# A change to a kernel

A Trainium2 kernel in raw Bass. Each change is traced through the code before it is run; then its result is given, and at the end why.

## The inputs

From the reference program:

~~~python
kernel_name = 'mk_hybrid_d1_jaxref_r4_18c4ee'
~~~

The reference program's inputs, by name, type and shape:

~~~text
L0_attn_a_x: float32 [16, 512, 256]
L0_attn_a_Wq: float32 [256, 256]
L0_attn_a_Wk: float32 [256, 256]
L0_attn_a_Wv: float32 [256, 256]
L0_attn_a_Wo: float32 [256, 256]
L0_attn_b_Wq: float32 [256, 256]
L0_attn_b_bq: float32 [256]
L0_attn_b_Wk: float32 [256, 256]
L0_attn_b_bk: float32 [256]
L0_attn_b_Wv: float32 [256, 256]
L0_attn_b_bv: float32 [256]
L0_attn_b_Wf: float32 [16, 256]
L0_attn_b_bf: float32 [16]
L0_attn_b_Wo: float32 [256, 256]
L0_attn_b_bo: float32 [256]
L0_ffn_router_w: float32 [64, 256]
L0_ffn_w_gate: float32 [64, 256, 192]
L0_ffn_w_up: float32 [64, 256, 192]
L0_ffn_w_down: float32 [64, 192, 256]
L0_ffn_ws_gate_up: float32 [256, 384]
L0_ffn_ws_down: float32 [192, 256]
~~~

## The kernel

This version passes the check below. Parts that the changes do not touch are left out, as marked.

~~~python
import math
import numpy as np
def wait(eng, sem, value):
    if not isinstance(value, int) or value > 0:
        eng.wait_ge(sem, value)
def passed_by(eng, passed):
    eng.sem_inc(passed, 1)
def walk(eng, total, trip, look_back, stages):
    deepest = max(lag for lag, _ in stages)
    lead = trip * -(-(deepest + look_back) // trip)
    def step(s, k, peeled):
        for lag, stage in stages:
            if not peeled or 0 <= s - lag < total:
                stage(s - lag, (k - lag) % trip)
    for s in range(lead):
        step(s, s % trip, True)
    with eng.Fori(lead // trip, total // trip) as i:
        for k in range(trip):
            step(i * trip + k, k, False)
    for s in range(total, total + deepest):
# ... lines 21 to 26 stand in the diff
    from contextlib import ExitStack
    fp32, bf16 = mybir.dt.float32, mybir.dt.bfloat16
    ALU, ACT = mybir.AluOpType, mybir.ActivationFunctionType
    P, D, H, DK = 128, 256, 16, 16
    TPB, TRIP = 4, 8
    S = TPB * P
    SEQS = 16
    TILES = SEQS * TPB
    HALF = DK // 2
    with ExitStack() as ctx:
        def sb(name, shape, dt=fp32):
            return ctx.enter_context(nc.sbuf_tensor("a1_" + name, shape, dt))
        def pb(name, shape, dt=fp32):
            return ctx.enter_context(nc.psum_tensor("a1_" + name, shape, dt))
        def sem(name):
            return nc.alloc_semaphore("a1_" + name)
# ... lines 43 to 46 left out
        cos = sb("cos", [P, TPB, DK])
        sin = sb("sin", [P, TPB, DK])
        minus_half = sb("minus_half", [P, 1])
        eps = sb("eps", [P, 1])
        xt = sb("xt", [P, TRIP, D])
        stats = sb("stats", [P, 2, 6])
# ... lines 53 to 58 stand in the diff
        rot_sin = sb("rot_sin", [P, 2, 2 * D])
        qk = sb("qk", [P, 2, 2 * D])
        v = sb("v", [P, 2, TPB, D])
        rest = sb("rest", [P, 2, 2 * D])
        parts = sb("parts", [P, 2, 3, 4, S], bf16)
        ps_x = pb("ps_x", [P, 2, P])
        ps_qk = [pb(f"ps_qk{u}", [P, 2 * D]) for u in range(2)]
        ps_v = [pb(f"ps_v{u}", [P, D]) for u in range(2)]
        ps_t = [pb(f"ps_t{u}", [P, 4, P]) for u in range(2)]
        const_in, w_turned, w_copied, setup = sem("const_in"), sem("w_turned"), sem("w_copied"), sem("setup")
        x_loaded = [sem(f"x_loaded{k}") for k in range(TRIP)]
        stats_done, mv_done, ve_done, rstd_done, xn_done = (sem(n) for n in ("stats_done", "mv_done", "ve_done", "rstd_done", "xn_done"))
# ... lines 71 to 80 stand in the diff
                sp.dma_start(w_rows[:, 2 * i:2 * i + 2, :], w.rearrange("(c p) d -> p c d", p=P)).then_inc(const_in, 16)
            sp.dma_start(ident[:], const["ident"]).then_inc(const_in, 16)
            sp.dma_start(cos[:], const["cos"]).then_inc(const_in, 16)
            sp.dma_start(sin[:], const["sin"]).then_inc(const_in, 16)
            def load(n, k):
                j, u = k % TPB, k % 2
                wait(sp, xn_done, n - TRIP + 1)
                sp.dma_start(xt[:, k, :], x_in[bass.ds(n * P, P), :]).then_inc(x_loaded[k], 16)
            def store_v(n, k):
                if k % TPB == TPB - 1:
                    sp.wait_ge(v_copied, n + 1)
                    first = (n - TPB + 1) * P
                    sp.dma_start(dram["v"][bass.ds(first, S), :].rearrange("(t p) d -> p t d", p=P), v[:, k // TPB]).then_inc(v_stored[k // TPB], 16)
            def store_parts(n, k):
                if k % TPB == TPB - 1:
                    sp.wait_ge(high_done, n + 1)
                    sp.wait_ge(mid_done, n + 1)
# ... lines 98 to 107 stand in the diff
            nc.gpsimd.memset(eps[:], 1e-5).then_inc(setup, 1)
            pool.wait_ge(setup, 2)
            def inverse_deviation(n, k):
                j, u = k % TPB, k % 2
                pool.wait_ge(mv_done, n + 1)
                nc.gpsimd.tensor_tensor(var_eps[:, u], mean_var[:, j, 1:2], eps[:], ALU.add).then_inc(ve_done, 1)
                pool.wait_ge(ve_done, n + 1)
                nc.gpsimd.tensor_tensor(rstd[:, j], var_eps[:, u], minus_half[:], ALU.pow).then_inc(rstd_done, 1)
            def split(n, k):
                j, u = k % TPB, k % 2
                pool.wait_ge(mid_done, n + 1)
                nc.gpsimd.tensor_tensor(parts[:, k // TPB, 2, :, j * P:(j + 1) * P], rest[:, u, :].rearrange("p (g t) -> p g t", g=4), parts[:, k // TPB, 1, :, j * P:(j + 1) * P],
                                        ALU.subtract).then_inc(low_done, 1)
# ... lines 121 to 127 left out
        def _(dve):
# ... lines 129 to 134 left out
            def statistics(n, k):
                j, u = k % TPB, k % 2
                dve.wait_ge(x_loaded[k], 16 * (turns(n, k, TRIP) + 1))
                nc.vector.bn_stats(stats[:, u, :], xt[:, k, :]).then_inc(stats_done, 1)
                dve.wait_ge(stats_done, n + 1)
# ... lines 140 to 151 stand in the diff
                    dve.wait_ge(const_in, 16 * 6)
                dve.wait_ge(qk_projected, n + 1)
                wait(dve, qk_done, n - 1)
                heads = ps_qk[u][:].rearrange("p (h d) -> p h d", d=DK)
                turned = rot_sin[:, u, :].rearrange("p (h d) -> p h d", d=DK)
                cos_b = cos[:, j, :].rearrange("p (o d) -> p o d", o=1).to_broadcast([P, 2 * H, DK])
                nc.vector.tensor_tensor(rot_cos[:, u, :].rearrange("p (h d) -> p h d", d=DK), heads, cos_b, ALU.mult)
                for part in range(2):
                    dims = slice(part * HALF, (part + 1) * HALF)
                    sin_b = sin[:, j, dims].rearrange("p (o d) -> p o d", o=1).to_broadcast([P, 2 * H, HALF])
                    last = nc.vector.tensor_tensor(turned[:, :, dims], heads[:, :, 1 - part::2], sin_b, ALU.mult)
                last.then_inc(rot_done, 1)
            def remainder(n, k):
                j, u = k % TPB, k % 2
                dve.wait_ge(high_done, n + 1)
# ... lines 167 to 177 stand in the diff
                wait(act, v_projected, n - 1)
                nc.scalar.activation(xnT[:, u], ps_x[:], ACT.Copy).then_inc(xnT_done, 1)
            def evacuate_v(n, k):
                j, u = k % TPB, k % 2
                act.wait_ge(v_projected, n + 1)
                if j == 0:
                    wait(act, v_stored[k // TPB], 16 * turns(n, k, TRIP))
                nc.scalar.activation(v[:, k // TPB, j, :], ps_v[u][:], ACT.Copy).then_inc(v_copied, 1)
            def high(n, k):
                j, u = k % TPB, k % 2
                act.wait_ge(qk_turned, n + 1)
                if j == 0:
                    wait(act, parts_stored[k // TPB], 16 * turns(n, k, TRIP))
                nc.scalar.activation(parts[:, k // TPB, 0, :, j * P:(j + 1) * P], ps_t[u][:], ACT.Copy).then_inc(high_done, 1)
            def middle(n, k):
# ... lines 193 to 199 stand in the diff
            pe.wait_ge(const_in, 16 * 6)
            for i in range(6):
# ... lines 202 to 206 left out
            def turn_x(n, k):
                j, u = k % TPB, k % 2
                pe.wait_ge(xn_done, n + 1)
# ... lines 210 to 212 left out
                last.then_inc(x_turned, 1)
# ... lines 214 to 232 left out
def attention_mix(nc, dram, x_in, x_out, const):
# ... lines 234 to 238 left out
    P, D, H, DK, S = 128, 256, 16, 16, 512
    SEQS, QT = 16, S // P
    PAIRS = H // 2
    PERIOD = 2 * PAIRS
# ... lines 243 to 252 stand in the diff
    L_ATT, L_OUT, L_STORE = (10, 12), (11, 13), 14
# ... lines 254 to 267 left out
    with ExitStack() as ctx:
        def sb(name, shape, dt=fp32):
            return ctx.enter_context(nc.sbuf_tensor("a2_" + name, shape, dt))
        def pb(name, shape, dt=fp32):
            return ctx.enter_context(nc.psum_tensor("a2_" + name, shape, dt))
        def sem(name):
# ... lines 274 to 281 stand in the diff
        row_max = sb("row_max", [P, 2, QT, 2, 4])
        high = sb("high", [P, QT, 2, 4], bf16)
        high_low = sb("high_low", [P, QT, 2, 2, 4])
        m_parts = sb("m_parts", [2 * HALF, 2, S], bf16)
        probs = sb("probs", [P, 2, 4, QT, S])
        o_sb = sb("o_sb", [P, 2, S])
# ... lines 288 to 297 left out
        first_loaded = [[sem(f"first_loaded{u}{f}") for f in range(2)] for u in range(2)]
# ... lines 299 to 301 left out
        m_loaded = [sem(f"m_loaded{f}") for f in range(2)]
# ... lines 303 to 310 stand in the diff
                self.p, self.u = k % PAIRS, k // PAIRS % 2
            def count(self, per_pair, extra):
                return self.base * PERIOD * per_pair + self.k * per_pair + extra
            def ahead(self, pairs):
                return Pair(self.base, self.k + pairs)
# ... lines 316 to 331 left out
        def walk_pairs(eng, stages, unrolled=1):
# ... lines 333 to 338 left out
            for base in range(unrolled):
                for k in range(PERIOD):
                    step(base, k, True)
            with eng.Fori(unrolled, TOTAL // PERIOD) as base:
                for k in range(PERIOD):
                    step(base, k, False)
            for k in range(deepest):
                step(TOTAL // PERIOD, k, True)
# ... lines 347 to 358 stand in the diff
                wait(sp, m_drained, m_turn("shift", seq.ahead(4 * f + 3 + L_TURN)) + 1)
                for e in range(2):
                    for r in range(2):
                        row, at = SHIFT_ROW[e] + r, e * HALF + r * 4
                        sp.dma_start(qs[u][row:row + 1, f * HALF + e:(f + 1) * HALF:2, :], m_parts[at:at + 4, f, :]).then_inc(m_loaded[f], 16)
            def sequence(seq, b, u, last):
# ... lines 365 to 373 left out
                sp.dma_start(vs[:], x_rows(dram["v"], b)).then_inc(v_loaded, 16)
                if not last:
                    scores_read(before, 1)
                    load_qk(b + 1, 1 - u, 1, range(MAX_SLOTS), first_loaded)
                    load_qk(b + 1, 1 - u, 1, range(MAX_SLOTS, len(Q_PARTS)), rest_loaded)
                load_m(seq, u, 1)
                wait(sp, m_drained, m_turn("out1", before.ahead(-1 + L_OUT[1])) + 1)
# ... lines 381 to 393 stand in the diff
            for b in (SEQS - 2, SEQS - 1):
                sequence(Pair(b // 2, b % 2 * PAIRS), b, b % 2, b == SEQS - 1)
        @block.gpsimd
        def _(pool):
            def heads_of(u):
                return va[u][:].rearrange("p t (h w) -> p t h w", w=VW)
            for u in range(2):
                nc.gpsimd.memset(ks[u][32:64, 1::2, :], -1.0).then_inc(rows_set[u], 1)
                nc.gpsimd.memset(qs[u][32:64, 1::2, :], 0.0).then_inc(rows_set[u], 1)
                nc.gpsimd.memset(ks[u][96:98, 0::2, :], -1.0).then_inc(rows_set[u], 1)
                pool.wait_ge(rows_set[u], 3)
# ... lines 405 to 407 left out
            for u in range(2):
                nc.gpsimd.memset(heads_of(u)[:, :, :, DK:DK + 1], 1.0).then_inc(va_ones, 1)
            pool.wait_ge(va_ones, 2)
            def split(n, step):
# ... lines 412 to 416 left out
                nc.gpsimd.tensor_copy(high[:], row_max[:, group % 2]).then_inc(high_set, 1)
                pool.wait_ge(high_set, quarter(n))
                passed_by(pool, pool_passed)
                nc.gpsimd.tensor_copy(high_low[:, :, :, 0, :], high[:]).then_inc(high_wide, 1)
                pool.wait_ge(high_wide, quarter(n))
                nc.gpsimd.tensor_tensor(high_low[:, :, :, 1, :], row_max[:, group % 2], high_low[:, :, :, 0, :], ALU.subtract).then_inc(low_set, 1)
# ... lines 423 to 435 left out
            def store(q):
                def stage(n, step):
                    if n.p != PAIRS - 1:
                        return
                    pool.wait_ge(m_drained, m_turn(f"out{q}", n.ahead(L_OUT[q])) + 1)
                    row = n.base * (2 * S) + (n.k // PAIRS) * S + q * 2 * P
# ... lines 442 to 449 stand in the diff
                wait(pe, w_copied, i)
# ... lines 451 to 454 left out
            def max_products(t):
# ... lines 456 to 462 stand in the diff
                        rows = slice(ROW[e][0], ROW[e][0] + MAX_SLOTS * DK)
                        last = nc.tensor.matmul(m_bank(name, step)[:, e, :], qs[u][rows, 2 * n.p + e, t * P:(t + 1) * P], ks[u][rows, 2 * n.p + e, :],
# ... lines 465 to 467 left out
            def turn_shift(n, step):
                if n.p % 4 != 3:
                    return
                pe.wait_ge(low_set, n.base * (PERIOD // 4) + n.k // 4 + 1)
                wait(pe, m_drained, m_turn("shift", step) + 1 - M_RING)
# ... lines 473 to 476 left out
            def scores(i):
                def stage(n, step):
                    u, e, t = n.u, i // QT, i % QT
                    if n.p % 4 == 0 and i == 0:
                        f = n.p // 4
                        pe.wait_ge(rest_loaded[u][f], 16 * 4 * (len(Q_PARTS) - MAX_SLOTS) * (n.base + n.k // PERIOD + 1))
                        pe.wait_ge(rows_set[u], 3)
                        pe.wait_ge(m_loaded[f], n.base * 128 + n.k // PAIRS * 64 + 64)
# ... lines 485 to 490 left out
            def mix_values(second):
                def stage(n, step):
                    t = 2 * (n.k % 2) + second
                    group = n.k // 2
                    if t == 0:
                        pe.wait_ge(s_drained, s_turn("score7", n.ahead(1 + L_S)) + 1)
                        wait(pe, o_copied, n.base * (PERIOD // 2) + group)
                        if n.p == 0:
                            pe.wait_ge(va_done, n.base * 2 + n.k // PAIRS + 1)
# ... lines 500 to 505 left out
            def turn_output(n, step):
# ... lines 507 to 509 left out
                pe.wait_ge(o_copied, n.base * (PERIOD // 2) + group + 1)
# ... lines 511 to 545 left out
        def _(dve):
# ... lines 547 to 563 left out
                nc.vector.tensor_copy(m_parts[:, f, :], m_bank("shift", step)[0:2 * HALF, 0, :]).then_inc(m_drained, 1)
            def normalise(n, step):
                if n.p % 2 != 1:
                    return
                group = n.k // 2
                dve.wait_ge(m_filled, m_turn("output", step) + 1)
                heads = m_bank("output", step)[:, 0, :].rearrange("p (t j w) -> p t j w", t=QT, w=VW)
                nc.vector.reciprocal(rden[:, group % 2], heads[:, :, :, DK]).then_inc(rden_done, 1)
                dve.wait_ge(rden_done, n.base * (PERIOD // 2) + group + 1)
                h0 = 4 * (n.p // 2)
                dst = att[:, n.u, :, h0 * DK:(h0 + 4) * DK].rearrange("p t (j d) -> p t j d", d=DK)
                over = rden[:, group % 2].rearrange("p t (j o) -> p t j o", o=1).to_broadcast([P, QT, 4, DK])
                nc.vector.tensor_tensor(dst, heads[:, :, :, 0:DK], over, ALU.mult).then_inc(m_drained, 1)
# ... lines 577 to 616 left out
def moe_front(nc, tag, dram, x_in, x_out, const):
# ... lines 618 to 621 left out
    P, D, T, E, SF, CAP = 128, 256, 8192, 64, 192, 128
    SR = SF - P
    TILES, TPR = T // P, 4
    ROUNDS, S = TILES // TPR, TPR * P
    XB, RB = 3, 4
    OWN, EARLY_BUFFERS, KEPT_BUFFERS = 4, 4, 4
    XT = 10
# ... lines 629 to 631 left out
    slots, slots_f = const["slots"], const["slots_f"]
# ... lines 633 to 639 left out
    with ExitStack() as ctx:
        def sb(name, shape, dt=fp32):
            return ctx.enter_context(nc.sbuf_tensor(f"{tag}f_" + name, shape, dt))
        def pb(name, shape, dt=fp32):
            return ctx.enter_context(nc.psum_tensor(f"{tag}f_" + name, shape, dt))
        def sem(name):
            return nc.alloc_semaphore(f"{tag}f_" + name)
# ... lines 647 to 657 left out
        early, at = const["early"], 0
# ... lines 659 to 666 left out
        mean_var = sb("mean_var", [P, 2, TPR, 2])
        var_eps = sb("var_eps", [P, 2, TPR, 1])
        rstd = sb("rstd", [P, 2, TPR, 1])
        row = in_early("k t d", [RB, TPR, D + E])
        x_turned = const["kept"][:].rearrange("p (r c s) -> p r c s", r=XT, c=2)
# ... lines 672 to 691 left out
        ps_h = [pb(f"ps_h{i}", [P, S]) for i in range(3)]
        ps_d = [pb(f"ps_d{q}", [P, 2, D]) for q in range(2)]
        setup, w_turned, w_copied, pad_stored = (sem(n) for n in ("setup", "w_turned", "w_copied", "pad_stored"))
# ... lines 695 to 701 stand in the diff
             "exp_done", "chosen_done", "picked_done", "total_done", "recip_done", "gate_done", "counted"))
        (reached_done, rise_ready, rise_done, tiles_counted, place_ready, below_done, number_done, empty_done, slots_done) = (sem(n) for n in (
            "reached_done", "rise_ready", "rise_done", "tiles_counted", "place_ready", "below_done", "number_done", "empty_done", "slots_done"))
# ... lines 705 to 711 stand in the diff
            return t[r * S:(r + 1) * S, :].rearrange("(t p) d -> p t d", p=P)
        def in_turn(stages):
# ... lines 714 to 718 left out
        @block.sync
# ... lines 720 to 725 stand in the diff
                sp.dma_start(xr[:, r % 2], rounds_of(x_in, r)).then_inc(xr_loaded[r % 2], 16)
            def store_rows(s):
                sp.wait_ge(gate_done, s + 1)
                sp.dma_start(rounds_of(dram["rows"], s), row[:, s % RB]).then_inc(row_stored[s % RB], 16)
            def store(r):
                sp.wait_ge(added, 2 * (r + 1))
                sp.dma_start(rounds_of(x_out, r), xo[:, r % 2]).then_inc(stored[r % 2], 16)
# ... lines 733 to 735 left out
            sp.dma_start(dram["rows"][T:T + P, :], zeros[:]).then_inc(pad_stored, 16)
            def load_weights(i):
                for to, source in pair_of_weights(const, i, i):
                    sp.dma_start(to, source).then_inc(w_loaded, 16)
            def load_early(i):
                if i == 0:
                    sp.wait_ge(gate_done, ROUNDS)
                    sp.wait_ge(x_was_turned, 2 * ROUNDS)
                    for k in range(RB):
                        sp.wait_ge(row_stored[k], 16 * ROUNDS // RB)
# ... lines 746 to 751 left out
            in_turn([(lambda i: i, lambda i: load(i + XB - 1), ROUNDS - XB + 1), (lambda i: ROUNDS + i, load_weights, OWN),
                     (lambda i: ROUNDS + L_GATE + 1 + i, load_early, EARLY_BUFFERS), (lambda i: shared_at(last_round(i)) + 1, load_kept, KEPT_BUFFERS),
                     (shared_at, load_residual, ROUNDS),
# ... lines 755 to 762 stand in the diff
            nc.gpsimd.memset(eps[:], 1e-5).then_inc(setup, 1)
# ... lines 764 to 773 left out
            def inverse_deviation(s):
# ... lines 775 to 778 left out
                wait(pool, xn_done, TPR * (s - 1))
                nc.gpsimd.tensor_tensor(rstd[:, s % 2], var_eps[:, s % 2], minus_half[:].rearrange("p (t o) -> p t o", o=1).to_broadcast([P, TPR, 1]),
                                        ALU.pow).then_inc(rstd_done, 1)
            def gates(s):
                pool.wait_ge(recip_done, s + 1)
                wait(pool, row_stored[s % RB], 16 * (s // RB))
                nc.gpsimd.tensor_tensor(row[:, s % RB, :, D:], picked[:, s % 2], total[:, s % 2].to_broadcast([P, TPR, E]), ALU.mult).then_inc(gate_done, 1)
            def add(r):
                pool.wait_ge(xr_loaded[r % 2], 16 * (r // 2 + 1))
                for q in range(2):
                    half = xo[:, r % 2, 2 * q:2 * q + 2, :]
                    pool.wait_ge(down_copied, 2 * r + q + 1)
                    nc.gpsimd.tensor_tensor(half, half, xr[:, r % 2, 2 * q:2 * q + 2, :], ALU.add).then_inc(added, 1)
            in_turn([(lambda i: i, inverse_deviation, ROUNDS), (lambda i: i + L_GATE, gates, ROUNDS), (lambda r: shared_at(r) + 1, add, ROUNDS)])
        @block.vector
        def _(dve):
# ... lines 795 to 801 left out
            def statistics(s):
# ... lines 803 to 805 left out
            def aggregate(s):
                wait(dve, rstd_done, s - 1)
                wait(dve, xn_done, TPR * (s - 1))
                for t in range(TPR):
                    dve.wait_ge(stats_done, TPR * s + t + 1)
                    nc.vector.bn_aggr(mean_var[:, s % 2, t, :], stats[:, s % 2, t, :]).then_inc(mv_done, 1)
            def normalise(s):
                dve.wait_ge(rstd_done, s + 1)
                wait(dve, row_stored[s % RB], 16 * (s // RB))
                wait(dve, x_was_turned, 2 * (s - RB + 1))
                for t in range(TPR):
                    nc.vector.tensor_scalar(row[:, s % RB, t, 0:D], x[:, s % XB, t, :], mean_var[:, s % 2, t, 0:1], rstd[:, s % 2, t],
                                            ALU.subtract, ALU.mult).then_inc(xn_done, 1)
# ... lines 819 to 826 left out
            def shift(s):
# ... lines 828 to 841 left out
            def hidden(r):
# ... lines 843 to 845 left out
                nc.vector.tensor_tensor(hT[:, r % 2, 0, :], act_g[:, r % 2, 0, :], ps_h[1][:], ALU.mult).then_inc(h_done, 1)
                dve.wait_ge(silu_done, 2 * r + 2)
                nc.vector.tensor_tensor(hT[0:SR, r % 2, 1, :], act_g[0:SR, r % 2, 1, :], ps_h[2][SR:P, :], ALU.mult).then_inc(h_done, 1)
# ... lines 849 to 868 left out
            nc.vector.scalar_tensor_tensor(number[:], ps_x[:, 0, 0:E], float(P), count[:], ALU.mult, ALU.add).then_inc(number_done, 1)
            dve.wait_ge(number_done, 1)
            nc.vector.tensor_scalar(empty[:], number[:], float(T + P) - 0.5, spare_row[:], ALU.is_gt, ALU.mult).then_inc(empty_done, 1)
# ... lines 872 to 876 left out
        def _(act):
            def keep(q):
                def stage(s):
                    act.wait_ge(x_was_turned, 2 * s + q + 1)
                    wait(act, gated, 3 * (s - XT + 1))
                    nc.scalar.activation(x_turned[:, kept_at(s), :, 2 * q * P:2 * (q + 1) * P], ps_x[:], ACT.Copy).then_inc(x_kept, 1)
# ... lines 883 to 887 left out
            def silu(r):
# ... lines 889 to 891 left out
                act.wait_ge(gated, 3 * r + 3)
                nc.scalar.activation(act_g[0:SR, r % 2, 1, :], ps_h[2][0:SR, :], ACT.Silu).then_inc(silu_done, 1)
            def copy_down(r):
                wait(act, stored[r % 2], 16 * (r // 2))
                for q in range(2):
                    act.wait_ge(down_done, 2 * r + q + 1)
                    nc.scalar.activation(xo[:, r % 2, 2 * q:2 * q + 2, :], ps_d[q][:], ACT.Copy).then_inc(down_copied, 1)
            def copy_rise(k):
# ... lines 900 to 902 left out
            in_turn([(lambda i: i + L_NORM, keep(0), ROUNDS), (lambda i: i + L_NORM, keep(1), ROUNDS), (lambda k: ASSIGN[k], copy_rise, GROUPS),
                     (lambda r: shared_at(r) + 1, copy_down, ROUNDS), (lambda i: i + L_LOGITS, exponential, ROUNDS), (shared_at, silu, ROUNDS)])
        @block.tensor
        def _(pe):
# ... lines 907 to 912 left out
            def turn_x(q):
                def stage(s):
                    pe.wait_ge(xn_done, TPR * s + 2 * q + 2)
# ... lines 916 to 991 left out
def moe_experts(nc, tag, dram, x_out, const):
# ... lines 993 to 997 left out
    P, D, T, E, F = 128, 256, 8192, 64, 192
    PAIRS, C = E // 2, 2
    FH = F // C
    DK, H, VF, TERMS, FAR, NO_EXP = 16, 16, 256 + 16, 3, -1e30, -1e4
    WB, XB, YB, DB = len(const["w_buffers"]), 8, 4, 6
    slots, slots_f = const["slots"], const["slots_f"]
    L_SAME, L_TURN, L_GU, L_TURN_H, L_DOWN, L_SCATTER = 2, 3, 4, 5, 6, 7
    with ExitStack() as ctx:
        def sb(name, shape, dt=fp32):
            return ctx.enter_context(nc.sbuf_tensor(f"{tag}e_" + name, shape, dt))
        def pb(name, shape, dt=fp32):
            return ctx.enter_context(nc.psum_tensor(f"{tag}e_" + name, shape, dt))
        def sem(name):
            return nc.alloc_semaphore(f"{tag}e_" + name)
# ... lines 1012 to 1040 left out
        prepares = tag == "m1"
        b_w = [const["b_w_" + m] for m in "qkov"]
        f_rows = const["b_f_rows"]
        if prepares:
# ... lines 1045 to 1051 stand in the diff
                    if 0 <= s - lag < PAIRS:
                        stage(s - lag)
        @block.sync
        def _(sp):
            for i in range(WB, PAIRS):
                k = i % WB
                sp.wait_ge(y0_ready, i - WB + 1)
                sp.wait_ge(x_turned, 4 + (i - WB) * (PAIRS - 6) // (PAIRS - WB))
                for to, source in pair_of_weights(const, i, k):
                    sp.dma_start(to, source).then_inc(w_loaded[k], 16)
        @block.gpsimd
        def _(pool):
            def gather(j):
                def stage(i):
# ... lines 1066 to 1068 left out
                    pool.indirect_dma_start(xg[:, k, j, :], None, dram["rows"][:, :],
                                            bass.IndirectOffsetOnAxis(slots[:, 2 * i + j:2 * i + j + 1], 0)).then_inc(gathered[k], 16)
# ... lines 1071 to 1076 stand in the diff
            def scatter_second(i):
                pool.wait_ge(slots_1_done, i + 1)
                pool.wait_ge(y1_done, i + 1)
                wait(pool, scattered[1], 16 * i)
                pool.indirect_dma_start(x_out[:, :], bass.IndirectOffsetOnAxis(slots_1[:, i:i + 1], 0), y[:, i % YB, 1, :], None,
# ... lines 1082 to 1086 left out
        def _(pe):
            def spread_first(i):
                wait(pe, same_done, i)
                wait(pe, same_next_done, i - 1)
                nc.tensor.matmul(ps_r[:], slots_f[:, 2 * i:2 * i + 1].to_broadcast([P, P]), ident[:], start=True, stop=True).then_inc(spread_0, 1)
            def turn(i):
# ... lines 1093 to 1097 left out
                last.then_inc(x_turned, 1)
# ... lines 1099 to 1252 left out
def forget_attention(nc, x_in, x_out, const):
# ... lines 1254 to 1258 left out
    P, D, H, DK, B = 128, 256, 16, 16, 8
# ... lines 1260 to 1263 left out
    VF = D + H
    ROWS, HALVES, PAIR = 4, 2, 2
    HOLD = 18
# ... lines 1267 to 1270 left out
    with ExitStack() as ctx:
        def sb(name, shape, dt=fp32):
            return ctx.enter_context(nc.sbuf_tensor("b_" + name, shape, dt))
        def pb(name, shape, dt=fp32):
            return ctx.enter_context(nc.psum_tensor("b_" + name, shape, dt))
        def sem(name):
            return nc.alloc_semaphore("b_" + name)
# ... lines 1278 to 1287 left out
        xt = sb("xt", [P, HOLD, D])
        stats = sb("stats", [P, 2, 6])
        mean_var = sb("mean_var", [P, 4, 2])
        var_eps = sb("var_eps", [P, 2, 1])
        rstd = sb("rstd", [P, 4, 1])
        xn = sb("xn", [P, 4, D])
# ... lines 1294 to 1319 left out
        stored = [sem(f"stored{k}") for k in range(B)]
        (stats_done, mv_done, ve_done, rstd_done, xn_done, x_turned, xnT_done, vf_ready, v_copied, f_copied, p_ready, r_done, e_done, phi_done,
         low_done, abs_done, f_exp_done, f_log_done, log_done, upto_done, sums_ready, decay_done, spread_done, s_ready, weight_done,
         o_ready, o_copied, o_turned, den_done, att_done, att_turned, attT_done, out_ready, added) = (sem(n) for n in (
             "stats_done", "mv_done", "ve_done", "rstd_done", "xn_done", "x_turned", "xnT_done", "vf_ready", "v_copied", "f_copied",
# ... lines 1325 to 1331 stand in the diff
            for s in range(GROUPS + max(lag for lag, _ in stages)):
# ... lines 1333 to 1335 left out
        @block.sync
        def _(sp):
            def load(n):
                wait(sp, added, n - HOLD + 1)
                sp.dma_start(xt[:, n % HOLD, :], group_rows(x_in, n)).then_inc(x_loaded[n % HOLD], 16)
            def store(n):
                sp.wait_ge(added, n + 1)
                sp.dma_start(group_rows(x_out, n), xo[:, n % B, :]).then_inc(stored[n % B], 16)
            in_turn([(0, load), (HOLD - 1, store)])
            for k in range(B):
                sp.wait_ge(stored[k], 16 * GROUPS // B)
        @block.gpsimd
        def _(pool):
# ... lines 1349 to 1351 left out
            def clear_values(n):
                if n < VB:
                    nc.gpsimd.memset(v_aug[:, n, :, DK:DK + 1], 1.0).then_inc(cleared, 1)
                    nc.gpsimd.memset(v_aug[:, n, :, DK + 1:], 0.0).then_inc(cleared, 1)
            def inverse_deviation(n):
                pool.wait_ge(mv_done, n + 1)
                nc.gpsimd.tensor_tensor(var_eps[:, n % 2], mean_var[:, n % 4, 1:2], eps[:], ALU.add).then_inc(ve_done, 1)
                pool.wait_ge(ve_done, n + 1)
                wait(pool, xn_done, n - 3)
                nc.gpsimd.tensor_tensor(rstd[:, n % 4], var_eps[:, n % 2], minus_half[:], ALU.pow).then_inc(rstd_done, 1)
            def log_gates(n):
                pool.wait_ge(log_done, n // SG + 1)
                wait(pool, sums_ready, n - 1)
                nc.gpsimd.tensor_tensor(log_upto[:, n % 2], log_f[:, n // SG % 2, n % SG, :].rearrange("p (h o) -> p h o", o=1).to_broadcast([P, H, STEPS]),
                                        upto[:].rearrange("p (o t) -> p o t", o=1).to_broadcast([P, H, STEPS]), ALU.mult).then_inc(upto_done, 1)
            def expand(r):
                def stage(n):
# ... lines 1369 to 1372 left out
                    nc.gpsimd.tensor_tensor(spread[:, n % 2, heads].rearrange("p h t c -> p (h t) c"),
                                            decay[:, n % 3, heads].rearrange("p h (t o) -> p (h t) o", o=1).to_broadcast([P, 4 * STEPS, COLS]),
                                            own[:].rearrange("p (o t) -> p o t", o=1).to_broadcast([P, 4, P]), ALU.mult).then_inc(spread_done, 1)
# ... lines 1376 to 1379 left out
        def _(dve):
            def statistics(n):
                dve.wait_ge(x_loaded[n % HOLD], 16 * (n // HOLD + 1))
                nc.vector.bn_stats(stats[:, n % 2, :], xt[:, n % HOLD, :]).then_inc(stats_done, 1)
            def aggregate(n):
                dve.wait_ge(stats_done, n + 1)
                wait(dve, xn_done, n - 3)
                nc.vector.bn_aggr(mean_var[:, n % 4, :], stats[:, n % 2, :]).then_inc(mv_done, 1)
            def normalise(n):
                dve.wait_ge(rstd_done, n + 1)
                wait(dve, x_turned, n - 3)
                nc.vector.tensor_scalar(xn[:, n % 4, :], xt[:, n % HOLD, :], mean_var[:, n % 4, 0:1], rstd[:, n % 4],
                                        ALU.subtract, ALU.mult).then_inc(xn_done, 1)
# ... lines 1393 to 1405 left out
            def features(n):
                sg, blk = n // SG, n % SG
                half = blk % HALVES
# ... lines 1409 to 1443 left out
        def _(act):
# ... lines 1445 to 1449 left out
            def evacuate_x(n):
# ... lines 1451 to 1576 left out
def held_constants(nc, ctx, a):
    from concourse import mybir
    fp32 = mybir.dt.float32
    P, D, E, SF, STEPS = 128, 256, 64, 192, 16
    held, ahead = {}, []
    def hold(name, shape):
        held[name] = ctx.enter_context(nc.sbuf_tensor("held_" + name, shape, fp32))
# ... lines 1584 to 1590 left out
    source = a["L0_ffn_ws_gate_up"].rearrange("(c p) (h f) -> p c h f", p=P, h=2)
# ... lines 1592 to 1606 left out
    for name, parts in (("b_vf", "vf"), ("b_o", "o")):
        tile, at = hold(name, [P, sum(a["L0_attn_b_b" + m].shape[0] for m in parts)]), 0
        for m in parts:
            bias = a["L0_attn_b_b" + m]
# ... lines 1611 to 1615 left out
    for name, n in (("b_first_rows", P), ("b_terms", D + STEPS + D)):
        held[name] = ctx.enter_context(nc.sbuf_tensor("held_" + name, [P, n], mybir.dt.bfloat16))
# ... lines 1618 to 1620 left out
def program(nc, a):
# ... lines 1622 to 1624 left out
    P, D, T, E, SEQS, S = 128, 256, 8192, 64, 16, 512
    SPARE, F = P, 192
# ... lines 1627 to 1630 left out
    split = {"parts": scratch("parts", (SEQS, 12, P, S), bf16), "v": scratch("v", (T, D))}
    routed = {"rows": scratch("rows", (T + SPARE, D + E))}
# ... lines 1633 to 1639 stand in the diff
            buffers = []
            for memory, n in ((own, OWN), (early, EARLY), (kept, KEPT)):
                for k in range(n):
# ... lines 1643 to 1663 stand in the diff
def constants():
    P, S, DK, T = 128, 512, 16, 8192
    p = np.arange(P)
    angle = np.arange(S, dtype=np.float32)[:, None] * (1.0 / 10000.0 ** (np.arange(0, DK, 2, dtype=np.float32) / DK)).astype(np.float32)
    by_tile = lambda t: t.reshape(S // P, P, DK).transpose(1, 0, 2)
    item = np.arange(T // P)
# ... lines 1670 to 1700 left out
~~~

## The check

Each version is built for the chip and then run in the instruction-level simulator with its race detector on. The run must end, and the outputs must be finite and agree with the reference within bounds. A version can fail by a data race, a semaphore race, a deadlock, NaN or inf, wrong values, a read of memory that it has not written, or a refusal by the build. The simulator fills memory that was never written with NaN and refuses most reads of bytes that still belong to an earlier tile.

## Change 1, to the kernel above

~~~diff
--- before.py
+++ after.py
@@ -21,6 +21,19 @@
         step(s, s % trip, True)
 def turns(n, k, trip):
     return n // trip if isinstance(n, int) else (n - k) // trip
+Q_PARTS = (0, 0, 1, 1, 0, 2)
+K_PARTS = (0, 1, 0, 1, 2, 0)
+MAX_SLOTS = 3
+ROW = ((0, 16, 32, 48, 64, 80), (64, 80, 96, 0, 16, 32))
+def operands(parts, q, k, b, f, slots):
+    for tile, parts_of, half in ((q, Q_PARTS, 0), (k, K_PARTS, 2)):
+        for slot in slots:
+            src = parts[b, 4 * parts_of[slot] + half + f].rearrange("(g e d) t -> e d g t", e=2, d=16)
+            for e in range(2):
+                row = ROW[e][slot]
+                yield tile[row:row + 16, f * 8 + e:(f + 1) * 8:2, :], src[e]
+def first_operands(parts, q, k, b, f):
+    return operands(parts, q, k, b, f, range(MAX_SLOTS))
 def attention_project(nc, dram, x_in, wq, wk, wv, const, ahead):
     import concourse.bass as bass
     from concourse import mybir
@@ -53,6 +66,7 @@
         mean_var = sb("mean_var", [P, TPB, 2])
         var_eps = sb("var_eps", [P, 2, 1])
         rstd = sb("rstd", [P, TPB, 1])
+        shift = sb("shift", [P, TPB, 1])
         xn = sb("xn", [P, TPB, D])
         xnT = sb("xnT", [P, 2, 2, P])
         rot_cos = sb("rot_cos", [P, 2, 2 * D])
@@ -71,10 +85,10 @@
         x_turned, xnT_done, qk_projected, v_projected, v_copied = (sem(n) for n in ("x_turned", "xnT_done", "qk_projected", "v_projected", "v_copied"))
         rot_done, qk_done, qk_turned, high_done, rest_done, mid_done, low_done = (sem(n) for n in (
             "rot_done", "qk_done", "qk_turned", "high_done", "rest_done", "mid_done", "low_done"))
-        v_stored = [sem(f"v_stored{u}") for u in range(2)]
-        parts_stored = [sem(f"parts_stored{u}") for u in range(2)]
-        dve_passed, ahead_loaded = sem("dve_passed"), sem("ahead_loaded")
-        block = ctx.enter_context(nc.Block())
+        v_stored, parts_stored = const["v_stored"], const["parts_stored"]
+        dve_passed, ahead_loaded, first_in = sem("dve_passed"), sem("ahead_loaded"), sem("first_in")
+        shift_done = sem("shift_done")
+        block = ctx.enter_context(nc.Block(no_gpsimd_drain=True))
         @block.sync
         def _(sp):
             for i, w in enumerate((wq, wk, wv)):
@@ -98,10 +112,13 @@
                     sp.wait_ge(low_done, n + 1)
                     sp.dma_start(dram["parts"][turns(n, k % TPB, TPB)].rearrange("g p t -> p g t"),
                                  parts[:, k // TPB].rearrange("p k g t -> p (k g) t")).then_inc(parts_stored[k // TPB], 16)
-            walk(sp, TILES, TRIP, TRIP, [(0, load), (11, store_v), (14, store_parts)])
-            for s in range(2):
-                sp.wait_ge(v_stored[s], 16 * SEQS // 2)
-                sp.wait_ge(parts_stored[s], 16 * SEQS // 2)
+            def load_first(n, k):
+                if isinstance(n, int) and n in (5, 7):
+                    sp.wait_ge(parts_stored[0], 16)
+                    for to, source in first_operands(dram["parts"], const["first_qs"], const["first_ks"], 0, n // 2 - 2):
+                        sp.dma_start(to, source).then_inc(first_in, 16)
+            walk(sp, TILES, TRIP, TRIP, [(0, load), (11, store_v), (14, store_parts), (14, load_first)])
+            sp.wait_ge(first_in, 16 * 24)
         @block.gpsimd
         def _(pool):
             nc.gpsimd.memset(minus_half[:], -0.5).then_inc(setup, 1)
@@ -140,12 +157,11 @@
                 wait(dve, xn_done, n - 3)
                 passed_by(dve, dve_passed)
                 nc.vector.bn_aggr(mean_var[:, j, :], stats[:, u, :]).then_inc(mv_done, 1)
-            def normalise(n, k):
+            def centre(n, k):
                 j, u = k % TPB, k % 2
                 dve.wait_ge(rstd_done, n + 1)
-                wait(dve, x_turned, n - 3)
-                nc.vector.tensor_scalar(xn[:, j, :], xt[:, k, :], mean_var[:, j, 0:1], rstd[:, j],
-                                        ALU.subtract, ALU.mult).then_inc(xn_done, 1)
+                wait(dve, xn_done, n - 3)
+                nc.vector.tensor_scalar(shift[:, j], mean_var[:, j, 0:1], rstd[:, j], -1.0, ALU.mult, ALU.mult).then_inc(shift_done, 1)
             def rotate(n, k):
                 j, u = k % TPB, k % 2
                 if j == 0 and isinstance(n, int) and n == 0:
@@ -167,11 +183,16 @@
                 wait(dve, low_done, n - 1)
                 nc.vector.tensor_tensor(rest[:, u, :].rearrange("p (g t) -> p g t", g=4), ps_t[u][:], parts[:, k // TPB, 0, :, j * P:(j + 1) * P],
                                         ALU.subtract).then_inc(rest_done, 1)
-            walk(dve, TILES, TRIP, TRIP, [(0, statistics), (4, rotate), (6, remainder), (1, normalise)])
+            walk(dve, TILES, TRIP, TRIP, [(0, statistics), (4, rotate), (6, remainder), (1, centre)])
         @block.scalar
         def _(act):
             for held, source in ahead:
                 act.dma_start(held, source).then_inc(ahead_loaded, 16)
+            def normalise(n, k):
+                j, u = k % TPB, k % 2
+                act.wait_ge(shift_done, n + 1)
+                wait(act, x_turned, n - 3)
+                nc.scalar.activation(xn[:, j, :], xt[:, k, :], ACT.Identity, bias=shift[:, j], scale=rstd[:, j]).then_inc(xn_done, 1)
             def evacuate_x(n, k):
                 j, u = k % TPB, k % 2
                 act.wait_ge(x_turned, n + 1)
@@ -193,7 +214,7 @@
                 j, u = k % TPB, k % 2
                 act.wait_ge(rest_done, n + 1)
                 nc.scalar.activation(parts[:, k // TPB, 1, :, j * P:(j + 1) * P], rest[:, u, :].rearrange("p (g t) -> p g t", g=4), ACT.Copy).then_inc(mid_done, 1)
-            walk(act, TILES, TRIP, TRIP, [(7, middle), (2, evacuate_x), (3, evacuate_v), (5, high)])
+            walk(act, TILES, TRIP, TRIP, [(1, normalise), (7, middle), (2, evacuate_x), (3, evacuate_v), (5, high)])
             act.wait_ge(ahead_loaded, 16 * len(ahead))
         @block.tensor
         def _(pe):
@@ -243,10 +264,6 @@
     TOTAL = SEQS * PAIRS
     HALF = H // 2
     VW = 2 * DK
-    Q_PARTS = (0, 0, 1, 1, 0, 2)
-    K_PARTS = (0, 1, 0, 1, 2, 0)
-    MAX_SLOTS = 3
-    ROW = ((0, 16, 32, 48, 64, 80), (64, 80, 96, 0, 16, 32))
     SHIFT_ROW = (96, 48)
     K_ALL = (98, 112)
     L_TURN, L_S, L_MIX, L_OCOPY, L_OTURN = 1, 6, 8, 9, 10
@@ -274,8 +291,8 @@
             return nc.alloc_semaphore("a2_" + name)
         woT = sb("woT", [P, 2, D])
         ident, wo_rows = const["ident_sb"], const["wo_rows"]
-        qs = [sb(f"qs{u}", [P, H, S], bf16) for u in range(2)]
-        ks = [sb(f"ks{u}", [P, H, S], bf16) for u in range(2)]
+        qs = [const["first_qs"], sb("qs1", [P, H, S], bf16)]
+        ks = [const["first_ks"], sb("ks1", [P, H, S], bf16)]
         vs = sb("vs", [P, QT, D])
         va = [sb(f"va{u}", [P, QT, H * VW]) for u in range(2)]
         xr = [sb(f"xr{u}", [P, QT, D]) for u in range(2)]
@@ -303,8 +320,8 @@
         m_filled, m_drained, s_filled, s_drained = sem("m_filled"), sem("m_drained"), sem("s_filled"), sem("s_drained")
         high_set, high_wide, low_set = sem("high_set"), sem("high_wide"), sem("low_set")
         pv_done, o_copied, rden_done = sem("pv_done"), sem("o_copied"), sem("rden_done")
-        stored = [sem(f"stored{q}") for q in range(2)]
-        block = ctx.enter_context(nc.Block())
+        stored = const["x1_stored"]
+        block = ctx.enter_context(nc.Block(no_gpsimd_drain=True))
         class Pair:
             def __init__(self, base, k):
                 self.base, self.k = base, k
@@ -347,12 +364,8 @@
         @block.sync
         def _(sp):
             def load_qk(b, u, f, slots, loaded):
-                for tiles, parts_of, half in ((qs, Q_PARTS, 0), (ks, K_PARTS, 2)):
-                    for slot in slots:
-                        src = dram["parts"][b, 4 * parts_of[slot] + half + f].rearrange("(g e d) t -> e d g t", e=2, d=DK)
-                        for e in range(2):
-                            row = ROW[e][slot]
-                            sp.dma_start(tiles[u][row:row + DK, f * HALF + e:(f + 1) * HALF:2, :], src[e]).then_inc(loaded[u][f], 16)
+                for to, source in operands(dram["parts"], qs[u], ks[u], b, f, slots):
+                    sp.dma_start(to, source).then_inc(loaded[u][f], 16)
             def scores_read(seq, f):
                 wait(sp, s_filled, s_turn("score7", seq.ahead(4 * f + 3 + L_S)) + 1)
             def load_m(seq, u, f):
@@ -381,13 +394,14 @@
                 sp.dma_start(xr[u][:], x_rows(x_in, b)).then_inc(xr_loaded[u], 16)
             def x_rows(t, b):
                 return t[bass.ds(b * S, S), :].rearrange("(t p) d -> p t d", p=P)
-            for f in range(2):
-                load_qk(0, 0, f, range(MAX_SLOTS), first_loaded)
             sp.wait_ge(rows_set[0], 3)
             for f in range(2):
                 load_qk(0, 0, f, range(MAX_SLOTS, len(Q_PARTS)), rest_loaded)
             for b in range(4):
                 sequence(Pair(b // 2, b % 2 * PAIRS), b, b % 2, False)
+            for u in range(2):
+                sp.wait_ge(const["v_stored"][u], 16 * SEQS // 2)
+                sp.wait_ge(const["parts_stored"][u], 16 * SEQS // 2)
             with sp.Fori(2, SEQS // 2 - 1) as i:
                 for u in range(2):
                     sequence(Pair(i, u * PAIRS), 2 * i + u, u, False)
@@ -442,8 +456,6 @@
                     pool.dma_start(x_out[bass.ds(row, 2 * P), :].rearrange("(t p) d -> p t d", p=P), xo[:, q]).then_inc(stored[q], 16)
                 return stage
             walk_pairs(pool, [(L_TURN, split), (L_S, spread), (L_OUT[0] + 1, store(0)), (L_OUT[1] + 1, store(1))])
-            for q in range(2):
-                pool.wait_ge(stored[q], 16 * SEQS)
         @block.tensor
         def _(pe):
             for i in range(2):
@@ -456,7 +468,7 @@
                 def stage(n, step):
                     u = n.u
                     if n.p % 4 == 0 and t == 0:
-                        pe.wait_ge(first_loaded[u][n.p // 4], 16 * 4 * MAX_SLOTS * (n.base + 1))
+                        wait(pe, first_loaded[u][n.p // 4], 16 * 4 * MAX_SLOTS * (n.base + u))
                     name = f"max{t}"
                     wait(pe, m_drained, m_turn(name, step) + 1 - M_RING)
                     for e in range(2):
@@ -695,7 +707,7 @@
         x_loaded = [sem(f"x_loaded{k}") for k in range(XB)]
         xr_loaded = [sem(f"xr_loaded{k}") for k in range(2)]
         row_stored = [sem(f"row_stored{k}") for k in range(RB)]
-        stored = [sem(f"stored{k}") for k in range(2)]
+        stored = const[tag + "_shared_stored"]
         (stats_done, mv_done, ve_done, rstd_done, xn_done, x_was_turned, x_kept, logits_ready, top8_done, logit_done, exp_done, chosen_done,
          picked_done, total_done, recip_done, gate_done, counted) = (sem(n) for n in (
              "stats_done", "mv_done", "ve_done", "rstd_done", "xn_done", "x_was_turned", "x_kept", "logits_ready", "top8_done", "logit_done",
@@ -705,7 +717,7 @@
         w_loaded = sem("w_loaded")
         gated, silu_done, h_done, down_done, down_copied, added = (sem(n) for n in (
             "gated", "silu_done", "h_done", "down_done", "down_copied", "added"))
-        block = ctx.enter_context(nc.Block())
+        block = ctx.enter_context(nc.Block(no_gpsimd_drain=True))
         def kept_at(r):
             return (r - 6) % XT
         def rounds_of(t, r):
@@ -720,6 +732,9 @@
         def _(sp):
             def load(s):
                 wait(sp, xn_done, TPR * (s - XB + 1))
+                if s == ROUNDS - 1:
+                    for landed, value in const["x_stored"]:
+                        sp.wait_ge(landed, value)
                 sp.dma_start(x[:, s % XB], rounds_of(x_in, s)).then_inc(x_loaded[s % XB], 16)
             def load_residual(r):
                 wait(sp, stored[r % 2], 16 * (r // 2))
@@ -755,8 +770,6 @@
                      (lambda i: i + L_GATE, store_rows, ROUNDS), (lambda r: shared_at(r) + 1, store, ROUNDS)])
             sp.wait_ge(pad_stored, 16)
             sp.wait_ge(w_loaded, 48 * (OWN + EARLY_BUFFERS + KEPT_BUFFERS))
-            for k in range(2):
-                sp.wait_ge(stored[k], 16 * ROUNDS // 2)
         @block.gpsimd
         def _(pool):
             nc.gpsimd.memset(minus_half[:], -0.5).then_inc(setup, 1)
@@ -1045,7 +1058,7 @@
             b_rest = sb("b_rest", [P, VF + D])
             odd_even, far = sb("odd_even", [P, 2]), sb("far", [P, 2])
             den_row, first_row = sb("den_row", [P, 1]), sb("first_row", [P, 1])
-        block = ctx.enter_context(nc.Block())
+        block = ctx.enter_context(nc.Block(no_gpsimd_drain=True))
         def in_turn(stages):
             for s in range(PAIRS + max(lag for lag, _ in stages)):
                 for lag, stage in stages:
@@ -1071,6 +1084,9 @@
                 return stage
             def scatter_first(i):
                 pool.wait_ge(y0_done, i + 1)
+                if i == 0:
+                    for k in range(2):
+                        pool.wait_ge(const[tag + "_shared_stored"][k], 16 * T // 1024)
                 wait(pool, scattered[0], 16 * i)
                 pool.indirect_dma_start(x_out[:, :], bass.IndirectOffsetOnAxis(slots[:, 2 * i:2 * i + 1], 0), y[:, i % YB, 0, :], None,
                                         compute_op=ALU.add).then_inc(scattered[0], 16)
@@ -1325,7 +1341,7 @@
              "p_ready", "r_done", "e_done", "phi_done", "low_done", "abs_done", "f_exp_done", "f_log_done", "log_done", "upto_done", "sums_ready",
              "decay_done", "spread_done", "s_ready", "weight_done", "o_ready", "o_copied", "o_turned", "den_done", "att_done",
              "att_turned", "attT_done", "out_ready", "added"))
-        block = ctx.enter_context(nc.Block())
+        block = ctx.enter_context(nc.Block(no_gpsimd_drain=True))
         def group_rows(t, n):
             return t.rearrange("(s c) d -> s c d", s=STEPS)[:, bass.ds(n * COLS, COLS), :]
         def in_turn(stages):
@@ -1633,7 +1649,7 @@
     x0 = a["L0_attn_a_x"].rearrange("b s d -> (b s) d")
     x1, x3 = scratch("x1", (T, D)), scratch("x3", (T, D))
     x2 = scratch("x2", (T + SPARE, D))
-    def mixture(tag, x_in, x_out):
+    def mixture(tag, x_in, x_out, x_stored):
         with (nc.sbuf_tensor(tag + "_slots", [P, E], u32) as slots, nc.sbuf_tensor(tag + "_slots_f", [P, E], fp32) as slots_f,
               nc.sbuf_tensor(tag + "_own", [P, OWN * (GU + WD)], fp32) as own, nc.sbuf_tensor(tag + "_early", [P, EARLY * (GU + WD)], fp32) as early,
               nc.sbuf_tensor(tag + "_kept", [P, KEPT * (GU + WD)], fp32) as kept):
@@ -1643,21 +1659,25 @@
                     at = k * (GU + WD)
                     buffers.append((memory[:, at:at + GU].rearrange("p (j m c f) -> p j m c f", j=2, m=2, c=2),
                                     memory[0:F // 2, at + GU:at + GU + WD].rearrange("p (j c d) -> p j c d", j=2, c=2)))
-            const = dict(held, slots=slots, slots_f=slots_f, w_buffers=buffers, early=early, kept=kept, w_gate=a["L0_ffn_w_gate"], w_up=a["L0_ffn_w_up"], w_down=a["L0_ffn_w_down"])
+            const = dict(held, **landing, x_stored=x_stored, slots=slots, slots_f=slots_f, w_buffers=buffers, early=early, kept=kept, w_gate=a["L0_ffn_w_gate"], w_up=a["L0_ffn_w_up"], w_down=a["L0_ffn_w_down"])
             with nc.cleanup_on_exit():
                 moe_front(nc, tag, routed, x_in, x_out, const)
             with nc.cleanup_on_exit():
                 moe_experts(nc, tag, routed, x_out, const)
-    with ExitStack() as ctx:
+    with nc.cleanup_on_exit(), ExitStack() as ctx:
         held, ahead = held_constants(nc, ctx, a)
-        with nc.cleanup_on_exit():
-            attention_project(nc, split, x0, a["L0_attn_a_Wq"], a["L0_attn_a_Wk"], a["L0_attn_a_Wv"], dict(a, **held), ahead)
-        with nc.cleanup_on_exit():
-            attention_mix(nc, split, x0, x1, held)
-        mixture("m1", x1, x2)
+        landing = {name: [nc.alloc_semaphore(f"{name}{k}") for k in range(2)] for name in (
+            "v_stored", "parts_stored", "x1_stored", "m1_shared_stored", "m2_shared_stored")}
+        with nc.sbuf_tensor("first_qs", [P, 16, S], bf16) as first_qs, nc.sbuf_tensor("first_ks", [P, 16, S], bf16) as first_ks:
+            attention = dict(held, **landing, first_qs=first_qs, first_ks=first_ks)
+            with nc.cleanup_on_exit():
+                attention_project(nc, split, x0, a["L0_attn_a_Wq"], a["L0_attn_a_Wk"], a["L0_attn_a_Wv"], dict(a, **attention), ahead)
+            with nc.cleanup_on_exit():
+                attention_mix(nc, split, x0, x1, attention)
+        mixture("m1", x1, x2, [(landed, 16 * SEQS) for landed in landing["x1_stored"]])
         with nc.cleanup_on_exit():
             forget_attention(nc, x2[0:T, :], x3, held)
-        mixture("m2", x3, a["out"])
+        mixture("m2", x3, a["out"], [])
 _INS = ["L0_attn_a_x", "L0_attn_a_Wq", "L0_attn_a_Wk", "L0_attn_a_Wv", "L0_attn_a_Wo", "L0_attn_b_Wq", "L0_attn_b_bq", "L0_attn_b_Wk",
         "L0_attn_b_bk", "L0_attn_b_Wv", "L0_attn_b_bv", "L0_attn_b_Wf", "L0_attn_b_bf", "L0_attn_b_Wo", "L0_attn_b_bo",
         "L0_ffn_router_w", "L0_ffn_w_gate", "L0_ffn_w_up", "L0_ffn_w_down", "L0_ffn_ws_gate_up", "L0_ffn_ws_down"]
~~~

### Trace

1. Inventory, in diff order.
- `operands`, `first_operands`, `Q_PARTS`, `K_PARTS`, `ROW` and `MAX_SLOTS` move to module level.
- Project: new tile `shift` [P,4,1] and semaphores `first_in`, `shift_done`. `v_stored` and `parts_stored` come from `const`. The Block takes `no_gpsimd_drain`.
- Project SP: new stage `load_first` at lag 14. The final waits on both stored pairs go, and a wait on `first_in` comes in.
- DVE: `normalise` becomes `centre`. ACT gains `normalise` at lag 1.
- Mix: `qs[0]` and `ks[0]` are `first_qs` and `first_ks`. The load of b=0's first slots goes, the PE count changes, the stored waits move into SP after four sequences, and the end waits on `stored` go.
- MoE front: `stored` is outer, `x_stored` is waited at the last load, and the end waits go. Experts: a wait in `scatter_first`.
- Program: `landing`, an outer cleanup and new dictionary entries.

2. `operands` against the old `load_qk`. With H=16 the old HALF is 8, so `f * 8 + e:(f + 1) * 8:2` picks the same four heads. The source splits 128 rows as g=4, e=2, d=16, and the destination is 16 rows by 4 heads by 512. The yield order q then k, slot, e is the old order. Names are module level, so `MAX_SLOTS` and `Q_PARTS` in mix resolve.

3. `load_first` by hand. SP's deepest lag is 14, so lead = 8*ceil(22/8) = 24, and steps 0 to 23 are peeled with integer n.
- n=5 is step 19 and n=7 is step 21. f = 5//2-2 = 0 and 7//2-2 = 1.
- Inside Fori n is an expression, so `isinstance` is false. In the tail n is 50 and up, never 5 or 7.
- Each f gives 2 tiles * 3 slots * 2 = 12 DMAs, so two give 24, matching `16 * 24`.

4. Is `parts_stored[0] >= 16` exact? Sequence 0 is stored at n=3, step 17. The next increment on that semaphore is n=11, step 25, issued by SP after the wait. Only one DMA can have contributed, so 16 means all landed. The DRAM read of `parts[0]` is ordered.

5. The PE count in mix. Every `load_qk` of first slots posts 12*16 = 192, and the wait is `16 * 4 * MAX_SLOTS * (n.base + u)`.
- base 0, u=0: value 0, skipped by `wait`. The data came in project, landed by `first_in` before the block ends.
- base 0, u=1: 192, b=1.
- base 1, u=0: 192, b=2, the first counted load of that tile.
- base 7: u=0 needs 1344, from b=2,4..14, seven loads. u=1 needs 1536, from eight. All agree.

6. Do the mix memsets hit the preloaded rows? For e=1 the first slots lie in rows 64 to 111, and the memsets take 32:64 of odd heads. For e=0 the first slots lie in rows 0 to 47, and `ks[u][96:98, 0::2, :]` is elsewhere. The `rest` rows of b=0 (48 to 95 for e=0, 0 to 47 for e=1) are also disjoint from the preloaded rows. Lines 405 to 407 are left out.

7. `centre`. It reads `mean_var[:, j, 0:1]` and `rstd[:, j]` after `rstd_done >= n+1`. The mean was read by Pool before that, so it has landed. Writing `shift[:, j]` needs `xn_done >= n-3`, meaning ACT finished n-4, the slot's last reader. `-1.0` is an immediate beside one pointer scalar, which is legal. The result is -mean*rstd.

8. ACT `normalise`. `bias=shift[:, j]` and `scale=rstd[:, j]` are [P,1] operands. scale*x+bias is (x-mean)*rstd, which is right. Sources: `shift_done` carries DVE's knowledge of `rstd_done` and `x_loaded`. Reuse:
- `load` waits `xn_done >= n-7`, ACT's finish of n-8, and statistics of n-8 precede it.
- `statistics` waits `xn_done >= n-3` before its `bn_aggr`, which covers centre through `shift_done`.
- Pool overwrites `rstd[:, j]` only after `mv_done` n+1, issued after that same wait.
- `xn[:, j]` waits `x_turned >= n-3`.

9. Can the new ACT order deadlock? ACT step s begins with normalise(s-1), needing DVE centre(s-1), the last stage of DVE step s. DVE step s before that needs high(s-6), which is ACT step s-1, and statistics(s) needs xn s-4, ACT step s-3. rotate(s-4) needs PE work fed by evacuate_x(s-4), ACT step s-2. middle(s-7) needs remainder(s-7), DVE step s-1. PE turns xn of earlier tiles only. The listed edges go back in steps, but for ACT's normalise(s-1) on DVE's centre(s-1) of the same step s, and DVE step s needs only earlier ACT steps, so a cycle is not likely.

10. DRAM order after the removed waits. ACT `high` waits `parts_stored` for 16*turns at j=0, so before n=56 and n=60 it has seen 7 stores of each slot: sequences 0 to 13 are known landed at the block end. `evacuate_v` does this for v. Mix reads at most sequence 4 before the moved waits of 16*8 = 128, after which 14 and 15 are covered too.

11. SBUF after the removed waits. Sequence 15's `v` store (step 74) and `parts` store (step 77) may still be reading when project's tiles are freed. In mix, Pool writes `va` and SP writes `xr` before the moved waits. `v` lies roughly 38 to 46 KiB and `parts` 50 to 74 KiB into the region, and `va` roughly 38 to 54, though lines 43 to 46 are left out. So overlap is plausible and no printed semaphore orders it. In time, Pool first does large memsets of 4096 elements per partition each, several microseconds apiece, and SP first waits for `rows_set`. The block-end barrier also intervenes. The transfers take about 2 µs plus bytes at the port rate, by the Trainium skill's DMA page. Timing favours the store, but the order is not guaranteed. This stays open.

12. The same pattern for `xo` in mix and front. The last x1 rows are waited at `s == ROUNDS - 1` with 16*16, which is the full count per q. Earlier sequences need a reuse wait on `xo` in an unseen line. Front's last store is waited at experts' first scatter: 16*8192//1024 = 128 = 16*ROUNDS//2. scatter_second follows on the Pool queue, its stage order being unseen. The freed `xo` source carries step 11's question.

13. Names. `landing` is set before `mixture` runs. `tag + "_shared_stored"` exists for both tags. `dict(a, **attention)` carries stored and first tiles, and experts get the same `const`. The landing semaphores are allocated outside the inner cleanups, so those should leave them alone. `forget_attention` uses `held` only.

14. Weighing. Counts, slot reuse and DRAM order all close. The riskiest new access is mix's early writes over project's freed `v` and `parts` while the last stores may be in flight. Only elapsed time closes it, so a data race is the leading alternative, with a cleared or misordered landing semaphore far behind. DRAM hand-overs are arranged with care and the overlap cannot be fixed from the printed lines, so a pass is narrowly the forecast.

Verdict before the run: it passes the check (chance of passing: 60 in 100).

### Result

The version failed with a data race.

~~~text
RaceCondition: Single-core race (core 0)
WRITE(a2_row_max) without proper synchronization with prior op READ(a1_parts) that updates parts_stored0 to 128, but this WRITE only waited on parts_stored0 >= 112. The prior op is SDMA packets on HWDGE queue of SP (qSPDynamicHW) engines 0,1,2,3,4,5,6,7,8,9,10,11,12,13,14,15 (#123 on engine 0).
Prior Instruction I-296 :  SP DMACopy wait:S[a1_low_done]>=60 out=[dt.bfloat16@parts_set+11010048:[[512, 128], [65536, 12], [1, 512]]] in=[dt.bfloat16@a1_parts_set:[[12288, 128], [512, 12], [1, 512]]] queue=qSPDynamicHW mode=Copy oob_is_err=True cce_op=AluOpType.bypass single_packet=False ant_dge_precooked=True  update:S[parts_stored0]+=16
Current Instruction I-4735 : DVE TensorReduce wait:S[a2_m_filled]>=1 out=[dt.float32@a2_row_max_set:[[64, 128], [4, 2]]] in=[dt.float32@a2_ps_m0_set:[[1024, 128], [512, 2], [1, 512]]] op=AluOpType.max axis=AxisListType.X  update:S[a2_m_drained]++1
~~~

## Trying a fix

Step 11 found this: `parts_stored0` counts 112 when sequence 14's store reads `a1_parts`, and DVE overwrites those bytes as `a2_row_max` before 128. The end waits must return, as must those guarding `v` and, by step 12, both `xo` tiles, since engines write reused bytes immediately.

~~~diff
--- before.py
+++ after.py
@@ -120,4 +120,7 @@
             walk(sp, TILES, TRIP, TRIP, [(0, load), (11, store_v), (14, store_parts), (14, load_first)])
             sp.wait_ge(first_in, 16 * 24)
+            for s in range(2):
+                sp.wait_ge(v_stored[s], 16 * SEQS // 2)
+                sp.wait_ge(parts_stored[s], 16 * SEQS // 2)
         @block.gpsimd
         def _(pool):
@@ -457,4 +460,6 @@
                 return stage
             walk_pairs(pool, [(L_TURN, split), (L_S, spread), (L_OUT[0] + 1, store(0)), (L_OUT[1] + 1, store(1))])
+            for q in range(2):
+                pool.wait_ge(stored[q], 16 * SEQS)
         @block.tensor
         def _(pe):
@@ -771,4 +776,6 @@
             sp.wait_ge(pad_stored, 16)
             sp.wait_ge(w_loaded, 48 * (OWN + EARLY_BUFFERS + KEPT_BUFFERS))
+            for k in range(2):
+                sp.wait_ge(stored[k], 16 * ROUNDS // 2)
         @block.gpsimd
         def _(pool):
~~~

Each restored wait names the final count of its semaphore: 128 for `v_stored` and `parts_stored`, 256 for mix's `stored`, 128 for front's. The block ends after them, so later writers are ordered behind the stores' reads, and no wait can starve. The preload, ACT's `normalise` and `no_gpsimd_drain` stay. The later waits become redundant. The remaining risk is a hidden fault past the first report, from the missing drain or left-out lines, so a pass is likely. Chance of passing: 84 in 100.

The patched version passed the check.

The run confirms that the reported race is gone and no other shows in the simulator; the patched version was not run on a chip. The patch cures it but orders more than the reported race needs: all three closing groups return, giving up every store overlap across these block ends and leaving the moved waits redundant. The cause's "immediately" is false: DVE first waits `a2_m_filled>=1`. Its "Step 11 found this" credits too much: step 11 named neither sequence 14 nor `row_max`.

## Why change 1 failed

The deciding rule, from the Trainium skill's DMA page, is that only the full completion semaphore says that a DMA is done. Before the change, SP waited for the full count of both store pairs before project's block ended and its SBUF was freed.

A chip has no other guard here, so a late store could write row maxima into DRAM `parts`; not run, and for I-296 itself the time gap may be long.

The trace in hindsight. Step 11 found the hazard: stores of `parts` "may still be reading when project's tiles are freed" and "no printed semaphore orders it". It then let elapsed time and "the block-end barrier" weigh for a pass. Step 14 repeated "Only elapsed time closes it". The check reports accesses that nothing orders, so that sentence was already the finding.

Step 11 also looked only at sequence 15 and at `va` and `xr`. Step 10 had the needed number: waits at n=56 and n=60 prove sequences 0 to 13 only, so sequence 14 is open too. The early start of the maxima was visible: `wait(pe, first_loaded[u][n.p // 4], 16 * 4 * MAX_SLOTS * (n.base + u))` is skipped at base 0, u=0, so the maxima start without SP's loads in mix. The DVE stage that writes `row_max` stands in left-out lines; the report shows that it waits only for `a2_m_filled`.

Step 11's second suspect, the `v` store, and step 12's question about the freed `xo` tiles are both closed in the patched version by the restored waits. The one report names neither, so whether each would have raced by itself stays open. Step 7 has a slip without effect: Pool reads the variance, `mean_var[:, j, 1:2]`, not the mean. The mean is ordered because Pool waits for `mv_done` of the `bn_aggr` that writes both.

To carry over. When a block's closing waits on store semaphores are moved into a later block, check every engine that writes the freed SBUF there, not only the engine that took over the wait. Take each store's read as unfinished until its completion is ordered before the new write, whatever time has passed.
